# A change to a kernel

A Trainium2 kernel in Tile for eight cores. Each change is traced through the code before it is run; then its result is given, and at the end why.

## The inputs

From the reference program:

~~~python
kernel_name = 'mk_adj_preln_d1_adj_r2_330335'
_drawn_inputs = setup_float32
def setup_float32(seed: int=0):
    np.random.seed(seed)
    _w = jnp.asarray
    def _rec_inputs():
        import jax
        import jax.numpy as jnp
        _gk = jax.random.key(0)
        x = -0.003407 + 1.001 * jax.random.normal(jax.random.fold_in(_gk, 1), (64, 128, 128), jnp.float32)
        _a = jax.random.bernoulli(jax.random.fold_in(_gk, 2), 0.015625, (64, 128, 128))
        _a = jnp.logical_or(_a, jnp.swapaxes(_a, -1, -2))
        _a = jnp.logical_or(_a, jnp.eye(128, dtype=bool))
        _af = _a.astype(jnp.float32)
        _af = _af * jax.random.uniform(jax.random.fold_in(_gk, 3), (64, 128, 128), jnp.float32, 0.05, 1)
        adj = _af
        return (x, adj)
    x, adj = _rec_inputs()
    def _L0_gnn_setup():
        import jax, jax.numpy as jnp
        import numpy as np
        B, S, H, HID = (1, 512, 128, 128)
        LN_EPS = 1e-05
        def _layernorm(y, gamma, beta):
            mu = jnp.mean(y, axis=-1, keepdims=True)
            var = jnp.mean(jnp.square(y - mu), axis=-1, keepdims=True)
            return (y - mu) * jax.lax.rsqrt(var + LN_EPS) * gamma + beta
        key = jax.random.key(0)
        ks = jax.random.split(key, 8)
        x = jax.random.normal(ks[0], (B, S, H), dtype=jnp.float32)
        adj = jax.random.uniform(ks[1], (B, S, S), dtype=jnp.float32)
        W1 = jax.random.normal(ks[2], (2 * H, HID), dtype=jnp.float32) / np.sqrt(2 * H)
        b1 = jnp.zeros((HID,), dtype=jnp.float32)
        W2 = jax.random.normal(ks[3], (HID, HID), dtype=jnp.float32) / np.sqrt(HID)
        b2 = jnp.zeros((HID,), dtype=jnp.float32)
        gamma = jnp.ones((HID,), dtype=jnp.float32)
        beta = jnp.zeros((HID,), dtype=jnp.float32)
        return {'x': x, 'adj': adj, 'W1': W1, 'b1': b1, 'W2': W2, 'b2': b2, 'gamma': gamma, 'beta': beta}
    _L0_gnn_all = _L0_gnn_setup()
    _L0_gnn_in = {k: v for k, v in _L0_gnn_all.items() if k in ('W1', 'b1', 'W2', 'b2', 'gamma', 'beta')}
    del _L0_gnn_all
    return {'x': x, 'adj': adj, 'L0_gnn_W1': _L0_gnn_in['W1'], 'L0_gnn_b1': _L0_gnn_in['b1'], 'L0_gnn_W2': _L0_gnn_in['W2'], 'L0_gnn_b2': _L0_gnn_in['b2'], 'L0_gnn_gamma': _L0_gnn_in['gamma'], 'L0_gnn_beta': _L0_gnn_in['beta']}
def setup_float32(seed=0):
    import zlib
    import numpy as np
    out = dict(_drawn_inputs(seed))
    spreads = {'L0_gnn_b1': (0.0, 0.1),
     'L0_gnn_b2': (0.0, 0.1),
     'L0_gnn_gamma': (1.0, 0.2),
     'L0_gnn_beta': (0.0, 0.1)}
    factors = {}
    for name, (base, spread) in spreads.items():
        noise = np.random.default_rng([zlib.crc32(name.encode()), seed]).standard_normal(out[name].shape)
        drawn = base * np.exp(spread * noise) if base else spread * noise
        out[name] = jnp.asarray(drawn.astype(out[name].dtype))
    for name, factor in factors.items():
        out[name] = (out[name] * factor).astype(out[name].dtype)
    return out
def setup_inputs():
    return {k: jnp.asarray(v).astype(jnp.bfloat16) for k, v in setup_float32(0).items()}
~~~

## The kernel

This version passes the check below.

~~~python
from contextlib import ExitStack
from concourse import mybir
from concourse.bass import MemoryType
from concourse.libnrt import PhysicalAddress
from concourse.replica_groups import get_dma_mask_from_physical, logical_to_physical_core_id
BF = mybir.dt.bfloat16
F32 = mybir.dt.float32
I32 = mybir.dt.int32
U16 = mybir.dt.uint16
ALU = mybir.AluOpType
ACT = mybir.ActivationFunctionType
AX = mybir.AxisListType
LN_EPS = 1e-5
def input_shard_spec():
    c = ("core_a", "core_b", "hbm")
    return {"x": (c, None, None), "adj": (c, None, None)}
def kernel(tc, ins, outs):
    nc = tc.nc
    x, adj = ins["x"], ins["adj"]
    W1, b1, W2, b2 = ins["L0_gnn_W1"], ins["L0_gnn_b1"], ins["L0_gnn_W2"], ins["L0_gnn_b2"]
    gamma, beta = ins["L0_gnn_gamma"], ins["L0_gnn_beta"]
    out = outs[0]
    NB, T = 8, 6
    V = 16 - T
    BIG = float(1 << 23)
    NORM = [(0, 2), (2, 4), (4, 8)]
    SEND = [(0, 2), (2, 4), (4, 6), (6, 8)]
    with ExitStack() as es:
        const = es.enter_context(tc.sbuf_pool(name="const", bufs=1))
        work = es.enter_context(tc.sbuf_pool(name="work", bufs=2))
        deep = es.enter_context(tc.sbuf_pool(name="deep", bufs=3))
        keep = es.enter_context(tc.sbuf_pool(name="keep", bufs=8))
        dram = es.enter_context(tc.tile_pool(name="dram", bufs=1, space=MemoryType.DRAM))
        psb = es.enter_context(tc.psum_pool(name="psb", bufs=2))
        ps1 = es.enter_context(tc.psum_pool(name="ps1", bufs=1))
        def ctile(name, shape, dt):
            return const.tile(shape, dt, name=name)
        x_sb = ctile("x_sb", [128, NB, 128], BF)
        a_sb = ctile("a_sb", [128, NB, 128], BF)
        w1_sb = ctile("w1_sb", [128, 2, 128], BF)
        w2_sb = ctile("w2_sb", [128, 128], BF)
        rows = ctile("rows", [128, 3, 128], BF)
        cols = ctile("cols", [128, 2], BF)
        for n, (lo, hi) in enumerate(NORM):
            nc.sync.dma_start(out=x_sb[:, lo:hi, :], in_=x[lo:hi].rearrange("b i h -> i b h"))
            eng = nc.scalar if n < 2 else nc.sync
            eng.dma_start(out=a_sb[:, lo:hi, :], in_=adj[lo:hi].rearrange("b i j -> i b j"))
            if n == 0:
                nc.sync.dma_start(out=w1_sb[:], in_=W1[:, :].rearrange("(c h) k -> h c k", c=2))
        nc.sync.dma_start(out=w2_sb[:], in_=W2[:, :])
        def iota(t, pattern, base, cm):
            nc.gpsimd.iota(t[:], pattern=pattern, base=base, channel_multiplier=cm,
                           allow_small_or_imprecise_dtypes=True)
        jrow = ctile("jrow", [128, 128], F32)
        iota(jrow, [[-1, 128]], (1 << 23) + 127, 0)
        ident = ctile("ident", [128, 128], BF)
        nc.gpsimd.memset(ident[:], 0.0)
        nc.gpsimd.affine_select(out=ident[:], in_=ident[:], compare_op=ALU.not_equal, fill=1.0,
                                base=0, pattern=[[-1, 128]], channel_multiplier=1)
        jcol = ctile("jcol", [128, 1], F32)
        iota(jcol, [[0, 1]], 127 * 512, -512)
        nc.gpsimd.dma_start(out=rows[:, 0, :], in_=b2[:].partition_broadcast(128))
        nc.gpsimd.dma_start(out=cols[:, 0:1], in_=b1[:].unsqueeze(1))
        nc.gpsimd.dma_start(out=cols[:, 1:2], in_=b2[:].unsqueeze(1))
        for n, v in enumerate((gamma, beta)):
            nc.gpsimd.dma_start(out=rows[:, 1 + n, :], in_=v[:].partition_broadcast(128))
        ecol = ctile("ecol", [128, 1], F32)
        iota(ecol, [[0, 1]], 0, 1)
        vrow = ctile("vrow", [128, V], F32)
        iota(vrow, [[1, V]], 0, 0)
        tri = ctile("tri", [128, 128], BF)
        nc.gpsimd.memset(tri[:], 1.0)
        nc.gpsimd.affine_select(out=tri[:], in_=tri[:], compare_op=ALU.is_ge, fill=0.0,
                                base=0, pattern=[[1, 128]], channel_multiplier=-1)
        fld = ctile("fld", [128, NB, 2, 17], BF)
        nc.gpsimd.memset(fld[:], 0.0)
        H = ctile("H", [128, NB, 129], BF)
        nc.gpsimd.memset(H[:, :, 0:1], 1.0)
        every = ctile("every", [128, 8, NB, 128], BF)
        eps = ctile("eps", [128, 1], F32)
        nc.vector.memset(eps[:], LN_EPS)
        ones = ctile("ones", [128, 1], BF)
        nc.vector.memset(ones[:], 1.0 / 128)
        hT = ctile("hT", [128, NB, 128], BF)
        hh = ctile("hh", [128, NB, 2, 128], BF)
        key = ctile("key", [128, NB, 128], F32)
        key2 = ctile("key2", [128, NB, 128], F32)
        mx = ctile("mx", [128, NB, 16], F32)
        sh = ctile("sh", [128, NB, 16], I32)
        sh16 = sh[:].bitcast(U16).rearrange("p b (t c) -> p b t c", c=2)
        adjs = sh[:].bitcast(BF).rearrange("p b (t c) -> p b t c", c=2)[:, :, :, 1]
        sa = ctile("sa", [128, NB], F32)
        xp = ctile("xp", [128, NB, 128], F32)
        def jr(b, t):
            return fld[:, b, 0, t:t + 1]
        def fields(sl, ss):
            nc.vector.tensor_scalar(sh[:, sl, ss], mx[:, sl, ss].bitcast(I32), 9, None,
                                    op0=ALU.logical_shift_left)
            nc.vector.tensor_copy(fld[:, sl, 0, ss], sh16[:, sl, ss, 0])
        stats = {}
        def norm_a(g):
            lo, hi = NORM[g]
            n_b = hi - lo
            st = work.tile([128, 4, 6], F32, name="st")
            mv = work.tile([128, 4, 2], F32, name="mv")
            rs = work.tile([128, 2, 4], F32, name="rs")
            stats[g] = mv, rs
            for n in range(n_b):
                nc.vector.bn_stats(st[:, n, :], x_sb[:, lo + n, :])
            for n in range(n_b):
                nc.vector.bn_aggr(mv[:, n, :], st[:, n, :])
            nc.scalar.activation(rs[:, 0, 0:n_b], mv[:, 0:n_b, 1], ACT.Sqrt, bias=eps[:])
        def norm_b(g):
            lo, hi = NORM[g]
            n_b = hi - lo
            mv, rs = stats[g]
            nc.vector.reciprocal(rs[:, 0, 0:n_b], rs[:, 0, 0:n_b])
            nc.vector.scalar_tensor_tensor(rs[:, 1, 0:n_b], mv[:, 0:n_b, 0], -1.0, rs[:, 0, 0:n_b],
                                           op0=ALU.mult, op1=ALU.mult)
            xn = work.tile([128, 4, 128], BF, name="xn")
            pT = ps1.tile([128, 4, 128], BF, name="pT", tag="O")
            for n in range(n_b):
                if g < 2:
                    nc.scalar.activation(xn[:, n, :], x_sb[:, lo + n, :], ACT.Identity,
                                         scale=rs[:, 0, n:n + 1], bias=rs[:, 1, n:n + 1])
                else:
                    nc.gpsimd.tensor_scalar(xn[:, n, :], x_sb[:, lo + n, :], rs[:, 0, n:n + 1],
                                            rs[:, 1, n:n + 1], op0=ALU.mult, op1=ALU.add)
                nc.tensor.transpose(pT[:, n, :], xn[:, n, :], ident[:])
            nc.scalar.activation(hT[:, lo:hi, :], pT[:, 0:n_b, :], ACT.Relu)
            pH = ps1.tile([128, 4, 2, 128], F32, name="pH", tag="Y")
            for n in range(n_b):
                nc.tensor.matmul(pH[:, n], lhsT=hT[:, lo + n, :], rhs=w1_sb[:], start=True, stop=True)
            nc.scalar.activation(hh[:, lo:hi], pH[:, 0:n_b], ACT.Copy)
        def top(g):
            lo, hi = NORM[g]
            nc.vector.scalar_tensor_tensor(key[:, lo:hi, :], a_sb[:, lo:hi, :].bitcast(U16), 128.0,
                                           jrow[:].unsqueeze(1).to_broadcast([128, hi - lo, 128]),
                                           op0=ALU.mult, op1=ALU.add)
            for b in range(lo, hi):
                nc.vector.max(mx[:, b, 0:8], key[:, b, :])
            fields(slice(lo, hi), slice(0, 8))
        jB = {}
        def indices(lo, hi):
            n = (hi - lo) * T
            pJ = ps1.tile([128, 128], BF, name="pJ", tag="O")
            jf = work.tile([128, 4 * T], BF, name="jf")
            nc.vector.tensor_copy(jf[:, 0:n].rearrange("p (b t) -> p b t", t=T), fld[:, lo:hi, 0, 0:T])
            nc.tensor.transpose(pJ[0:n, :], jf[:, 0:n], ident[:])
            jT = work.tile([4 * T, 128], BF, name="jT")
            nc.scalar.activation(jT[0:n, :], pJ[0:n, :], ACT.Copy)
            jd = dram.tile([4 * T, 128], BF, name=f"jd{lo}")
            nc.sync.dma_start(out=jd[0:n, :], in_=jT[0:n, :])
            for b in range(lo, hi):
                jB[b] = keep.tile([128, T, 128], BF, name="jB")
                nc.sync.dma_start(out=jB[b][:].rearrange("p t i -> p (t i)"),
                                  in_=jd[(b - lo) * T:(b - lo + 1) * T, :]
                                  .rearrange("t i -> (t i)").partition_broadcast(128))
        w2c = ctile("w2c", [128, 128], BF)
        w2g = ctile("w2g", [128, 129], BF)
        nc.gpsimd.memset(w2g[:, 128:129], 0.0)
        b2g = ctile("b2g", [128, 128], F32)
        b1c = ctile("b1c", [128, 1], F32)
        b2c = ctile("b2c", [128, 1], F32)
        m2 = ctile("m2", [128, 2], F32)
        def weights():
            nc.vector.reduce_sum(m2[:, 0:1], w2_sb[:], axis=AX.X)
            nc.vector.reduce_sum(m2[:, 1:2], rows[:, 0, :], axis=AX.X)
            nc.vector.tensor_scalar(m2[:], m2[:], 1.0 / 128, None, op0=ALU.mult)
            nc.vector.tensor_scalar(w2c[:], w2_sb[:], m2[:, 0:1], None, op0=ALU.subtract)
            nc.gpsimd.tensor_copy(b1c[:], cols[:, 0:1])
            nc.gpsimd.tensor_scalar(b2c[:], cols[:, 1:2], m2[:, 1:2], None, op0=ALU.subtract)
            nc.gpsimd.tensor_tensor(w2g[:, 0:128], w2c[:], rows[:, 1, :], op=ALU.mult)
            nc.gpsimd.tensor_scalar(b2g[:], rows[:, 0, :], m2[:, 1:2], None, op0=ALU.subtract)
            nc.gpsimd.tensor_tensor(b2g[:], b2g[:], rows[:, 1, :], op=ALU.mult)
        def cuts(n):
            return [(lo, min(lo + 4, n)) for lo in range(0, n, 4)]
        def front(n, jcols, pre, jb=None):
            P = deep.tile([128, 8, 128], BF, name="P")
            if jb is None:
                pA = ps1.tile([128, 8, 128], BF, name="pA", tag="W")
                for t in range(n):
                    nc.tensor.transpose(pA[:, t, :], jcols(t).to_broadcast([128, 128]), ident[:])
                jb = pA
            nc.vector.tensor_scalar(P[:, 0:n, :], jb[:, 0:n, :], jcol[:], None, op0=ALU.is_equal)
            h = deep.tile([128, 8, 128], BF, name="h")
            sq = deep.tile([128, 8, 128], BF, name="sq")
            pP = psb.tile([128, 8, 128], F32, name="pP", tag="P")
            for lo, hi in cuts(n):
                pre(pP, P, lo, hi)
            nc.scalar.activation(h[:, 0:n, :], pP[:, 0:n, :], ACT.Relu, bias=b1c[:])
            pY = ps1.tile([128, 8, 128], F32, name="pY", tag="Y")
            for lo, hi in cuts(n):
                nc.tensor.matmul(pY[:, lo:hi, :], lhsT=w2c[:], rhs=h[:, lo:hi, :], start=True, stop=True)
            nc.scalar.activation(sq[:, 0:n, :], pY[:, 0:n, :], ACT.Square, bias=b2c[:])
            pV = pP[:, 7, :]
            for t in range(n):
                nc.tensor.matmul(pV[:, t:t + 1], lhsT=sq[:, t, :], rhs=ones[:], start=True, stop=True)
            sd = deep.tile([128, 8], F32, name="sd")
            nc.scalar.activation(sd[:, 0:n], pV[:, 0:n], ACT.Sqrt, bias=eps[:])
            return h, sd
        def weigh(n, h, sd, aw, sw):
            nc.vector.reciprocal(sd[:, 0:n], sd[:, 0:n])
            w = deep.tile([128, 8], BF, name="w")
            nc.vector.scalar_tensor_tensor(w[:, 0:n], aw, 1.0, sd[:, 0:n], op0=ALU.mult, op1=ALU.mult,
                                           accum_out=sw)
            pW = ps1.tile([128, 8, 128], BF, name="pW", tag="W")
            for t in range(n):
                nc.tensor.transpose(pW[:, t, :], w[:, t:t + 1].to_broadcast([128, 128]), ident[:])
            return w, pW
        def weighted(n, h, pW):
            wh = deep.tile([128, 8, 128], BF, name="wh")
            nc.vector.tensor_tensor(wh[:, 0:n, :], pW[:, 0:n, :], h[:, 0:n, :], op=ALU.mult)
            return wh
        state = {}
        def S1(b):
            def pre(pP, P, lo, hi):
                nc.tensor.matmul(pP[:, lo:hi, :], lhsT=w1_sb[:, 0, :],
                                 rhs=hT[:, b, :].unsqueeze(1).to_broadcast([128, hi - lo, 128]),
                                 start=True, stop=False)
                nc.tensor.matmul(pP[:, lo:hi, :], lhsT=hh[:, b, 1, :], rhs=P[:, lo:hi, :],
                                 start=False, stop=True)
            state[b] = front(T, lambda t: jr(b, t), pre, jB.get(b))
        def S2(b):
            h, sd = state[b]
            sw = keep.tile([128, 1], F32, name="sw")
            state[b] = h, weigh(T, h, sd, adjs[:, b, 0:T], sw[:])[1], sw
        def S3(b):
            h, pW, sw = state[b]
            wh = weighted(T, h, pW)
            whs = keep.tile([128, 3, 128], BF, name="whs")
            nc.gpsimd.tensor_tensor(whs[:], wh[:, 0:3, :], wh[:, 3:6, :], op=ALU.add)
            state[b] = whs, sw
        E = ctile("E", [128, NB, 128], BF)
        ET = ctile("ET", [128, NB, 128], BF)
        Y2 = ctile("Y2", [128, NB, 130], BF)
        sel = ctile("sel", [128, 4, NB, V], F32)
        F = ctile("F", [128, NB, 2, V + 1], F32)
        rk = ctile("rk", [128, NB], F32)
        av = ctile("av", [128, NB], F32)
        jv = ctile("jv", [128, NB], BF)
        c2 = ctile("c2", [128, NB], BF)
        def second(sl):
            for b in range(sl.start, sl.stop):
                nc.vector.match_replace(key2[:, b, :], mx[:, b, 0:8], key[:, b, :], 0.0)
                nc.vector.max(mx[:, b, 8:16], key2[:, b, :])
        def counts(sl):
            nc.vector.tensor_scalar(sel[:, 0, sl], mx[:, sl, T:16], BIG + 128, None, op0=ALU.is_ge)
            with nc.allow_low_precision("integers below 17"):
                nc.vector.reduce_sum(c2[:, sl], sel[:, 0, sl], axis=AX.X)
            fields(sl, slice(8, 16))
            nc.scalar.activation(fld[:, sl, 1, T:16], adjs[:, sl, T:16], ACT.Copy)
        def prefix(sl):
            for lo in range(sl.start, sl.stop, 4):
                pE = ps1.tile([128, 4, 128], F32, name="pE", tag="O")
                for n in range(4):
                    nc.tensor.matmul(pE[:, n, :], lhsT=c2[:, lo + n:lo + n + 1].to_broadcast([128, 128]),
                                     rhs=tri[:], start=True, stop=True)
                nc.vector.tensor_scalar(H[:, lo:lo + 4, 1:129], pE[:], ecol[:], None, op0=ALU.is_le)
            pO2 = ps1.tile([128, NB], F32, name="pO2", tag="O")
            nc.tensor.matmul(pO2[:, sl], lhsT=tri[:], rhs=c2[:, sl], start=True, stop=True)
            nc.vector.tensor_tensor(fld[:, sl, 0, 16], pO2[:, sl], c2[:, sl], op=ALU.subtract)
            nc.vector.tensor_tensor(ET[:, sl], H[:, sl, 0:128], H[:, sl, 1:129], op=ALU.subtract)
            pE2 = ps1.tile([128, NB, 128], BF, name="pE2", tag="O")
            for b in range(sl.start, sl.stop):
                nc.tensor.transpose(pE2[:, b, :], ET[:, b, :], ident[:])
            nc.scalar.activation(E[:, sl], pE2[:, sl], ACT.Copy)
            pF = ps1.tile([128, NB, 2, V + 1], F32, name="pF", tag="O")
            for b in range(sl.start, sl.stop):
                nc.tensor.matmul(pF[:, b], lhsT=E[:, b, :], rhs=fld[:, b, :, T:17], start=True, stop=True)
            nc.scalar.activation(F[:, sl], pF[:, sl], ACT.Copy)
        def entries(sl):
            m = sl.stop - sl.start
            nc.vector.tensor_scalar(rk[:, sl], F[:, sl, 0, V], -1.0, ecol[:], op0=ALU.mult, op1=ALU.add)
            nc.vector.tensor_tensor(sel[:, 1, sl], vrow[:].unsqueeze(1).to_broadcast([128, m, V]),
                                    rk[:, sl].unsqueeze(2).to_broadcast([128, m, V]), op=ALU.is_equal)
            nc.vector.tensor_tensor(sel[:, 2, sl], sel[:, 1, sl], F[:, sl, 0, 0:V], op=ALU.mult)
            with nc.allow_low_precision("7-bit integers, times 512"):
                nc.vector.reduce_sum(jv[:, sl], sel[:, 2, sl], axis=AX.X)
            nc.vector.tensor_tensor(sel[:, 3, sl], sel[:, 1, sl], F[:, sl, 1, 0:V], op=ALU.mult)
            nc.vector.reduce_sum(av[:, sl], sel[:, 3, sl], axis=AX.X)
        def residual(sl):
            nc.vector.reduce_sum(sa[:, sl], adjs[:, sl, :], axis=AX.X)
            for b in range(sl.start, sl.stop):
                nc.gpsimd.tensor_scalar(xp[:, b, :], rows[:, 2, :], sa[:, b:b + 1], None, op0=ALU.mult)
                nc.gpsimd.tensor_tensor(xp[:, b, :], xp[:, b, :], x_sb[:, b, :], op=ALU.add)
        def edges1(sl):
            lo, hi = sl.start, sl.stop
            def pre(pP, P, t0, t1):
                for t in range(t0, t1):
                    nc.tensor.matmul(pP[:, t, :], lhsT=hh[:, lo + t, 0, :], rhs=E[:, lo + t, :],
                                     start=True, stop=False)
                    nc.tensor.matmul(pP[:, t, :], lhsT=hh[:, lo + t, 1, :], rhs=P[:, t, :],
                                     start=False, stop=True)
            state["e"] = front(hi - lo, lambda t: jv[:, lo + t:lo + t + 1], pre)
        def edges2(sl):
            h, sd = state["e"]
            junk = work.tile([128, 1], F32, name="junk")
            w, pW = weigh(sl.stop - sl.start, h, sd, av[:, sl], junk[:])
            state["e"] = h, w, pW
        def edges3(sl):
            h, w, pW = state["e"]
            m = sl.stop - sl.start
            wh = weighted(m, h, pW)
            nc.vector.tensor_copy(Y2[:, sl, 128], w[:, 0:m])
            pY2 = ps1.tile([128, m, 128], F32, name="pY2", tag="O")
            for t in range(m):
                nc.tensor.matmul(pY2[:, t, :], lhsT=wh[:, t, :], rhs=w2g[:, 0:128], start=True, stop=True)
            nc.scalar.activation(Y2[:, sl, 0:128], pY2[:], ACT.Copy)
        mine = ctile("mine", [128, NB, 128], BF)
        def final(b):
            whs, sw = state[b]
            pO = ps1.tile([128, 129], F32, name="pO", tag="O")
            nc.tensor.matmul(pO[:], lhsT=ET[:, b, :], rhs=Y2[:, b, 0:129], start=True, stop=False)
            for t in range(3):
                nc.tensor.matmul(pO[:], lhsT=whs[:, t, :], rhs=w2g[:], start=False, stop=(t == 2))
            t0 = work.tile([128, 128], F32, name="t0")
            s1 = work.tile([128, 1], F32, name="s1")
            nc.vector.tensor_tensor(s1[:], sw[:], pO[:, 128:129], op=ALU.add)
            nc.vector.scalar_tensor_tensor(t0[:], b2g[:], s1[:], pO[:, 0:128], op0=ALU.mult, op1=ALU.add)
            nc.gpsimd.tensor_tensor(mine[:, b, :], t0[:], xp[:, b, :], op=ALU.add)
        out_v = out[:, :, :].rearrange("(r b) i l -> i r b l", r=8)
        g0, g1 = slice(0, 4), slice(4, 8)
        al = slice(0, NB)
        manual = es.enter_context(tc.manual_schedule(engines={mybir.EngineType.DVE}))
        norm_a(0)
        top(0)
        norm_b(0)
        norm_a(1)
        weights()
        S1(0)
        top(1)
        norm_b(1)
        indices(2, 4)
        S1(1)
        norm_a(2)
        top(2)
        norm_b(2)
        indices(4, 8)
        nc.gpsimd.memset(every[:].bitcast(I32), 0)
        S2(0)
        second(g0)
        S1(2)
        S3(0)
        S2(1)
        second(g1)
        S3(1)
        S1(3)
        counts(al)
        S2(2)
        prefix(al)
        S3(2)
        S1(4)
        residual(al)
        S2(3)
        S3(3)
        entries(al)
        S1(5)
        S2(4)
        S3(4)
        with tc.collective(replica_groups=[list(range(8))], shared_outs=[every[:]], sems=len(SEND)) as cc:
            def send(n, last):
                for arm in tc.SwitchCoreId([mybir.EngineType.Pool]):
                    rank = arm.logical % 8
                    if rank:
                        if n is not None:
                            lo, hi = SEND[n]
                            dst = logical_to_physical_core_id(arm.logical - rank, arm.node_id_4, trn_type="TRN2")
                            pa = PhysicalAddress.from_phys(dst)
                            cc.remote_dma(every[:, rank, lo:hi, :], mine[:, lo:hi, :], remote_sem=cc.sems[n],
                                          pid=pa.pnc, routing_id=pa.rid,
                                          dma_engine_mask=get_dma_mask_from_physical(arm.pa.phys, dst))
                    else:
                        if n == 0:
                            cc.wait_entry_barrier(synchronizes=[every[:]])
                        inc = 0
                        for lg in range(1, 8):
                            src = logical_to_physical_core_id(arm.logical + lg, arm.node_id_4, trn_type="TRN2")
                            inc += get_dma_mask_from_physical(src, arm.pa.phys).bit_count()
                        if last is not None:
                            lo, hi = SEND[last]
                            cc.wait_inc(cc.sems[last], inc, acquire=[every[:, :, lo:hi, :]])
                if n is not None:
                    lo, hi = SEND[n]
                    nc.sync.dma_start(out=out_v[:, 0, lo:hi, :], in_=mine[:, lo:hi, :])
                if last is not None:
                    lo, hi = SEND[last]
                    for b in range(lo, hi):
                        nc.sync.dma_start(out=out_v[:, 1:8, b, :], in_=every[:, 1:8, b, :])
            edges1(g0)
            S2(5)
            S3(5)
            S1(6)
            edges2(g0)
            edges3(g0)
            edges1(g1)
            S2(6)
            S3(6)
            final(0)
            final(1)
            S1(7)
            send(0, None)
            edges2(g1)
            edges3(g1)
            final(2)
            final(3)
            send(1, 0)
            S2(7)
            S3(7)
            final(4)
            final(5)
            send(2, 1)
            final(6)
            final(7)
            send(3, 2)
            send(None, 3)
~~~

## The check

Each version is built for the chip and then run in the instruction-level simulator with its race detector on. The run must end, and the outputs must be finite and agree with the reference within bounds. A version can fail by a data race, a semaphore race, a deadlock, NaN or inf, wrong values, a read of memory that it has not written, or a refusal by the build. The simulator fills memory that was never written with NaN and refuses most reads of bytes that still belong to an earlier tile. Tile gives a tile its slot at its first write; tiles of one tag take their slots in the order in which the code first writes them, while other ready work may be reordered; a deadlock over slots is found when the kernel is built. The race detector takes semaphore waits and drains, with what follows from them, as order. Queue order serves between TensorE's matmuls and transposes, except in the row-tile case below; on another engine it does not order a compute instruction's write after an earlier compute instruction's read, whatever the distance. It also counts as data races, when nothing orders them, two engines on one PSUM bank and 32-partition quadrant, reads included; two matmuls from different row tiles of one tiling mode into one bank and quadrant; and two Pool instructions in which different Q7 cores both read or both write the same 16 partitions, the cores being counted from each operand's start partition. A wait on an engine's compute instruction covers its earlier compute instructions. Most reads of SBUF or PSUM bytes last written under another tensor's name are refused, padding included.

## Change 1, to the kernel above

~~~diff
--- before.py
+++ after.py
@@ -28,10 +28,11 @@
     with ExitStack() as es:
         const = es.enter_context(tc.sbuf_pool(name="const", bufs=1))
         work = es.enter_context(tc.sbuf_pool(name="work", bufs=2))
-        deep = es.enter_context(tc.sbuf_pool(name="deep", bufs=3))
+        deep = es.enter_context(tc.sbuf_pool(name="deep", bufs=4))
         keep = es.enter_context(tc.sbuf_pool(name="keep", bufs=8))
         dram = es.enter_context(tc.tile_pool(name="dram", bufs=1, space=MemoryType.DRAM))
         psb = es.enter_context(tc.psum_pool(name="psb", bufs=2))
+        ps3 = es.enter_context(tc.psum_pool(name="ps3", bufs=3))
         ps1 = es.enter_context(tc.psum_pool(name="ps1", bufs=1))
         def ctile(name, shape, dt):
             return const.tile(shape, dt, name=name)
@@ -128,10 +129,11 @@
                                             rs[:, 1, n:n + 1], op0=ALU.mult, op1=ALU.add)
                 nc.tensor.transpose(pT[:, n, :], xn[:, n, :], ident[:])
             nc.scalar.activation(hT[:, lo:hi, :], pT[:, 0:n_b, :], ACT.Relu)
-            pH = ps1.tile([128, 4, 2, 128], F32, name="pH", tag="Y")
-            for n in range(n_b):
-                nc.tensor.matmul(pH[:, n], lhsT=hT[:, lo + n, :], rhs=w1_sb[:], start=True, stop=True)
-            nc.scalar.activation(hh[:, lo:hi], pH[:, 0:n_b], ACT.Copy)
+            for q in range(0, n_b, 2):
+                pH = psb.tile([128, 2, 2, 128], F32, name="pH", tag="Y")
+                for n in range(2):
+                    nc.tensor.matmul(pH[:, n], lhsT=hT[:, lo + q + n, :], rhs=w1_sb[:], start=True, stop=True)
+                nc.scalar.activation(hh[:, lo + q:lo + q + 2], pH[:], ACT.Copy)
         def top(g):
             lo, hi = NORM[g]
             nc.vector.scalar_tensor_tensor(key[:, lo:hi, :], a_sb[:, lo:hi, :].bitcast(U16), 128.0,
@@ -174,7 +176,8 @@
             nc.gpsimd.tensor_scalar(b2g[:], rows[:, 0, :], m2[:, 1:2], None, op0=ALU.subtract)
             nc.gpsimd.tensor_tensor(b2g[:], b2g[:], rows[:, 1, :], op=ALU.mult)
         def cuts(n):
-            return [(lo, min(lo + 4, n)) for lo in range(0, n, 4)]
+            m = (n + 1) // 2
+            return [(0, m), (m, n)]
         def front(n, jcols, pre, jb=None):
             P = deep.tile([128, 8, 128], BF, name="P")
             if jb is None:
@@ -185,15 +188,15 @@
             nc.vector.tensor_scalar(P[:, 0:n, :], jb[:, 0:n, :], jcol[:], None, op0=ALU.is_equal)
             h = deep.tile([128, 8, 128], BF, name="h")
             sq = deep.tile([128, 8, 128], BF, name="sq")
-            pP = psb.tile([128, 8, 128], F32, name="pP", tag="P")
             for lo, hi in cuts(n):
+                pP = ps3.tile([128, 4, 128], F32, name="pP", tag="P")
                 pre(pP, P, lo, hi)
-            nc.scalar.activation(h[:, 0:n, :], pP[:, 0:n, :], ACT.Relu, bias=b1c[:])
-            pY = ps1.tile([128, 8, 128], F32, name="pY", tag="Y")
+                nc.scalar.activation(h[:, lo:hi, :], pP[:, 0:hi - lo, :], ACT.Relu, bias=b1c[:])
             for lo, hi in cuts(n):
-                nc.tensor.matmul(pY[:, lo:hi, :], lhsT=w2c[:], rhs=h[:, lo:hi, :], start=True, stop=True)
-            nc.scalar.activation(sq[:, 0:n, :], pY[:, 0:n, :], ACT.Square, bias=b2c[:])
-            pV = pP[:, 7, :]
+                pY = psb.tile([128, 4, 128], F32, name="pY", tag="Y")
+                nc.tensor.matmul(pY[:, 0:hi - lo, :], lhsT=w2c[:], rhs=h[:, lo:hi, :], start=True, stop=True)
+                nc.scalar.activation(sq[:, lo:hi, :], pY[:, 0:hi - lo, :], ACT.Square, bias=b2c[:])
+            pV = ps1.tile([128, 8], F32, name="pV", tag="V")
             for t in range(n):
                 nc.tensor.matmul(pV[:, t:t + 1], lhsT=sq[:, t, :], rhs=ones[:], start=True, stop=True)
             sd = deep.tile([128, 8], F32, name="sd")
@@ -215,10 +218,10 @@
         state = {}
         def S1(b):
             def pre(pP, P, lo, hi):
-                nc.tensor.matmul(pP[:, lo:hi, :], lhsT=w1_sb[:, 0, :],
+                nc.tensor.matmul(pP[:, 0:hi - lo, :], lhsT=w1_sb[:, 0, :],
                                  rhs=hT[:, b, :].unsqueeze(1).to_broadcast([128, hi - lo, 128]),
                                  start=True, stop=False)
-                nc.tensor.matmul(pP[:, lo:hi, :], lhsT=hh[:, b, 1, :], rhs=P[:, lo:hi, :],
+                nc.tensor.matmul(pP[:, 0:hi - lo, :], lhsT=hh[:, b, 1, :], rhs=P[:, lo:hi, :],
                                  start=False, stop=True)
             state[b] = front(T, lambda t: jr(b, t), pre, jB.get(b))
         def S2(b):
@@ -288,9 +291,9 @@
             lo, hi = sl.start, sl.stop
             def pre(pP, P, t0, t1):
                 for t in range(t0, t1):
-                    nc.tensor.matmul(pP[:, t, :], lhsT=hh[:, lo + t, 0, :], rhs=E[:, lo + t, :],
+                    nc.tensor.matmul(pP[:, t - t0, :], lhsT=hh[:, lo + t, 0, :], rhs=E[:, lo + t, :],
                                      start=True, stop=False)
-                    nc.tensor.matmul(pP[:, t, :], lhsT=hh[:, lo + t, 1, :], rhs=P[:, t, :],
+                    nc.tensor.matmul(pP[:, t - t0, :], lhsT=hh[:, lo + t, 1, :], rhs=P[:, t, :],
                                      start=False, stop=True)
             state["e"] = front(hi - lo, lambda t: jv[:, lo + t:lo + t + 1], pre)
         def edges2(sl):
@@ -322,42 +325,40 @@
         out_v = out[:, :, :].rearrange("(r b) i l -> i r b l", r=8)
         g0, g1 = slice(0, 4), slice(4, 8)
         al = slice(0, NB)
-        manual = es.enter_context(tc.manual_schedule(engines={mybir.EngineType.DVE}))
-        norm_a(0)
-        top(0)
-        norm_b(0)
-        norm_a(1)
-        weights()
-        S1(0)
-        top(1)
-        norm_b(1)
-        indices(2, 4)
-        S1(1)
-        norm_a(2)
-        top(2)
+        with tc.manual_schedule(engines={mybir.EngineType.DVE}):
+            norm_a(0)
+            top(0)
+            norm_b(0)
+            norm_a(1)
+            S1(0)
+            weights()
+            top(1)
+            norm_b(1)
+            indices(2, 4)
+            S1(1)
+            norm_a(2)
+            top(2)
+            second(slice(0, 2))
         norm_b(2)
         indices(4, 8)
         nc.gpsimd.memset(every[:].bitcast(I32), 0)
         S2(0)
-        second(g0)
+        S3(0)
         S1(2)
-        S3(0)
         S2(1)
-        second(g1)
         S3(1)
         S1(3)
+        second(slice(2, 8))
         counts(al)
         S2(2)
-        prefix(al)
         S3(2)
         S1(4)
+        prefix(al)
         residual(al)
         S2(3)
         S3(3)
         entries(al)
         S1(5)
-        S2(4)
-        S3(4)
         with tc.collective(replica_groups=[list(range(8))], shared_outs=[every[:]], sems=len(SEND)) as cc:
             def send(n, last):
                 for arm in tc.SwitchCoreId([mybir.EngineType.Pool]):
@@ -387,26 +388,28 @@
                     lo, hi = SEND[last]
                     for b in range(lo, hi):
                         nc.sync.dma_start(out=out_v[:, 1:8, b, :], in_=every[:, 1:8, b, :])
+            S2(4)
+            S3(4)
             edges1(g0)
+            S1(6)
             S2(5)
             S3(5)
-            S1(6)
             edges2(g0)
             edges3(g0)
             edges1(g1)
+            final(0)
+            final(1)
             S2(6)
             S3(6)
-            final(0)
-            final(1)
             S1(7)
             send(0, None)
             edges2(g1)
             edges3(g1)
             final(2)
             final(3)
-            send(1, 0)
             S2(7)
             S3(7)
+            send(1, 0)
             final(4)
             final(5)
             send(2, 1)
~~~

### Trace

1. The diff, hunk by hunk.
 - Pools: `deep` goes from 3 to 4 slots per tag; a PSUM pool `ps3` with `bufs=3` is added.
 - `norm_b`: `pH` becomes a `[128, 2, 2, 128]` F32 tile in `psb`, tag "Y", one per pair of graphs, with its own copy into `hh`.
 - `cuts(n)`: two halves instead of pieces of four.
 - `front`: `pP` becomes `[128, 4, 128]` per half in `ps3`, tag "P"; `pY` becomes `[128, 4, 128]` per half in `psb`, tag "Y"; `pV` gets its own tile in `ps1`, tag "V". Relu and Square run per half.
 - The two `pre` functions: the `pP` index is rebased to the half.
 - Schedule: manual DVE order covers only the first part; `weights()` moves behind `S1(0)`; `second` is split as 0:2 and 2:8; `prefix` moves behind `S1(4)`; several S2/S3/S1 calls move.
 - Collective part: `S2(4)`, `S3(4)` move inside; `S1(6)`, `final(0)`, `final(1)`, `S2(7)`, `S3(7)` and `send(1, 0)` are reordered.

2. PSUM space. Tag "P" is 4*128*4 = 2048 bytes, one bank, times 3 = 3 banks. Tag "Y" holds `pH` at 2*2*128*4 = 2048 bytes and `pY` at 2048 bytes, times 2 = 2 banks. `ps1` has tags "O" (largest 2048 bytes), "W" (8*128*2 = 2048) and "V" (padded to a bank): 3 banks. The sum is 8, which the Trainium skill gives as the number of banks per partition. It fits exactly. In `deep`, one more slot adds about 8.3 KiB per partition, far from the limit with `every` at 16 KiB as the largest constant tile.

3. `cuts` and the shapes. For `n` = 6, `m` = 3 and the halves are (0, 3) and (3, 6). For `n` = 4 they are (0, 2) and (2, 4). Each half needs at most 3 of the 4 rows of `pP`, 384 columns, within one bank. `P[:, lo:hi, :]` keeps the global index while `pP[:, 0:hi - lo, :]` is local; in `edges1` `pP[:, t - t0, :]` with t = 2, t0 = 2 gives row 0, and `hh[:, lo + t, 0, :]` stays global. `h[:, lo:hi, :]` and `sq[:, lo:hi, :]` together cover 0:n. The indices agree.

4. Accumulation flags. In `S1` the first matmul has `start=True` over the whole half and the second has `start=False` over the same columns, so nothing comes between them in the bank. In `edges1` a group for t closes with `stop=True` before t + 1 starts. A later start clears bits over the whole bank but not data, as the Trainium skill's PSUM page states, and the closed group is not added to again. Does `pH` lose anything? Each of its two matmuls is a group alone, so no.

5. `norm_b` pairs. For g = 0 and g = 1, `n_b` = 2 and q is 0 only. For g = 2, `lo` = 4 and q is 0, 2, so `hh[:, 4:6]` and `hh[:, 6:8]` are written from `hT` 4,5 and 6,7. All eight graphs are covered.

6. `weights()` behind `S1(0)`. Before, the order was `weights()` then `S1(0)`; now it is `S1(0)` then `weights()`. What does `S1(0)` read? It calls `front(T, ...)`, and `front` contains `nc.scalar.activation(h[:, lo:hi, :], pP[:, 0:hi - lo, :], ACT.Relu, bias=b1c[:])`, then `lhsT=w2c[:]`, then `bias=b2c[:]`.
 Who writes those? `b1c = ctile("b1c", [128, 1], F32)` only declares the tile; its one write is `nc.gpsimd.tensor_copy(b1c[:], cols[:, 0:1])`, inside `weights`. `w2c` has one write, `nc.vector.tensor_scalar(w2c[:], w2_sb[:], m2[:, 0:1], None, op0=ALU.subtract)`, also inside `weights`. `b2c` is written only by `nc.gpsimd.tensor_scalar(b2c[:], cols[:, 1:2], ...)`, again inside it.

7. Can something else supply the values in time? The only early memset near these tiles is `nc.gpsimd.memset(w2g[:, 128:129], 0.0)`, which touches `w2g`. `weights` is called once. Could the scheduler run `weights` before `S1(0)` and save it? Dependencies follow the order of the code: a read traced before a write becomes a write-after-read edge, so the writes in `weights` wait for the reads in `S1(0)`. The manual DVE order puts the `w2c` subtraction behind the DVE part of `S1(0)` as well. On every schedule the Relu of the first half of graph 0 takes its bias from bytes with no writer, and moreover from a tile that has had no first write and so no slot. This fault does not depend on timing.

8. Remaining places: slots. `h` lives from S1 to S3. After `S1(1)` the live tiles are 0 and 1; at `S1(2)` they are 1 and 2; at `S1(5)` 4 and 5. At `edges1(g0)` they are 5 and the edge tile, and after `S1(6)` three are live. After `S3(5)` two remain, and `edges3(g0)` frees the edge tile before `edges1(g1)`. The maximum is 3 of 4. Tag "W" has one slot: each `pW` from S2 is released by the S3 that now follows directly, and `edges2` and `edges3` are adjacent as well. No cycle appears.

9. Remaining places: top-k and prefix. `second(slice(0, 2))` reads `key` and `mx` of 0 and 1, written by `top(0)`. `second(slice(2, 8))` follows `top(1)` and `top(2)`. `counts(al)` comes after both, `prefix(al)` after `counts(al)`, `entries(al)` after `prefix(al)`, and `edges1(g0)` after `entries(al)`. Each read has its writer earlier.

10. Remaining places: sends. `final(0)` and `final(1)` follow `edges3(g0)` and precede `send(0, None)`; `final(2)` and `final(3)` precede `send(1, 0)`. Moving `S2(7)` and `S3(7)` ahead of that send touches no semaphore of `cc.sems`, and the wait counts are unchanged.

11. Weighing. The bank count, the halves, the slots and the sends close. What stands is the read of `b1c`, `w2c` and `b2c` in `S1(0)` with their only writes in the later `weights()`. The first met in code order is `b1c` as the Relu bias. If the read were let through, NaN would be the fill, but the read of unwritten memory comes earlier than any output. The forecast is a failure by reading memory that was never written.

Verdict before the run: it reads memory that it has not written, or goes out of bounds (chance of passing: 2 in 100).

### Result

The version read memory that it had not written, or went out of bounds.

~~~text
concourse.bass_interp.WorkerFailure: Worker process crashed during simulation: 1 (exit code 1), 2 (exit code 1), 3 (exit code 1), 4 (exit code 1), 5 (exit code 1), 6 (exit code 1), 7 (exit code 1), 8 (exit code 1)
Worker 1 raised RuntimeError: Attempt to read data for sbuf tensor b1c_173 (id: 34) accessed memory that's uninitialized
(The other workers' errors are in this exception's `raised`, and on stderr.)
~~~

## Trying a fix

Step 6 found this fault. The message's `b1c_173` is the tile `b1c`, the Relu bias that `S1(0)` reads before `weights()`. `b1c`, `w2c` and `b2c` need their writes first, so `weights()` goes back ahead of `S1(0)`.

~~~diff
--- before.py
+++ after.py
@@ -331,6 +331,6 @@
             norm_b(0)
             norm_a(1)
+            weights()
             S1(0)
-            weights()
             top(1)
             norm_b(1)
~~~

With `weights()` first, the reads of `b1c`, `w2c` and `b2c` become reads after writes, and so wait for them. The order of these two calls is that of the passing kernel, and neither tiles nor slots are added. PSUM stays at 8 banks and `h` at 3 live tiles of 4. The remaining risk is a fault that the early crash hid, in the freed DVE order or the moved sends; the recount found none. Chance of passing: 90 in 100.

The patched version passed the check.

The pass confirms that the reads of `b1c`, `w2c` and `b2c` before their writes, of which the message names the first, were the only fault this check meets, and that the banks, halves, slots and sends hold together in it; the patched version was not run on a chip. The patch cures the fault. It gives up the swap: in the manual DVE order, the compare that writes `P` in `S1(0)` again follows `weights()`. Splitting that part out of `front` is another place to mend.

## Why change 1 failed

The rule comes from the code and the message: a read traced before the only write has no producer to wait for. Before the change the call order alone protected these lines: `weights()` stood ahead of `S1(0)`, so each use of `b1c`, `w2c` and `b2c` waited for its write.

The fault would hold on a chip too (not run): nothing would order `S1(0)` after the writes, so graph 0 would use whatever SBUF held for the bias and weights.

The trace in hindsight. The forecast was right, by the right cause. Steps 6 and 7 decided it.

Step 2's "about 8.3 KiB" is loose: the six tiles of one more `deep` slot hold 4 * 2048 + 32 + 16 = 8240 bytes, about 8.05 KiB, before padding; nothing turns on it.

The first result already shows that the build accepted the slots and the bank count, since the workers were simulating when they stopped. It does not settle the halves or the sends; the patched version, which keeps those lines, passed and supports them.

To carry over. When a call is moved ahead of a set-up helper, list every constant tile the moved call reads and find each one's first write in code order; if only part of the call is independent of the helper, that part alone may move.
